# Move the layer-norm applications of the projection and routing phases from VectorE to ScalarE as scale-and-bias activations

A Trainium2 kernel in raw Bass, reviewed for correctness before it was run.

## The reference

~~~python
import numpy as np
import jax
import jax.numpy as jnp
def _softmax(x, axis=-1):
    return jax.nn.softmax(x, axis=axis)
def _gelu(x):
    return jax.nn.gelu(x, approximate=True)
def _silu(x):
    return jax.nn.silu(x)
def _sigmoid(x):
    return jax.nn.sigmoid(x)
def _layernorm(x, axis=-1, eps=1e-05):
    m = jnp.mean(x, axis=axis, keepdims=True)
    v = jnp.var(x, axis=axis, keepdims=True)
    return (x - m) / jnp.sqrt(v + eps)
def _scatter_add(tgt, idx, src, axis=0):
    return tgt.at[idx].add(src)
def _segment_sum(src, seg, n):
    return jax.ops.segment_sum(src, seg, n)
kernel_name = 'mk_seq_preln_d1_jaxref_r4_509993'
def setup_inputs(seed: int=0):
    np.random.seed(seed)
    _w = jnp.asarray
    def _L0_attn_setup():
        import jax, jax.numpy as jnp
        import numpy as np
        DIM = 256
        HEADS = 16
        HEAD_DIM = DIM // HEADS
        def apply_rope(x):
            B, S, H, D = x.shape
            half = D // 2
            freqs = 1.0 / 10000.0 ** (jnp.arange(half, dtype=jnp.float32) / half)
            pos = jnp.arange(S, dtype=jnp.float32)
            angles = pos[:, None] * freqs[None, :]
            sin = jnp.sin(angles)[None, :, None, :]
            cos = jnp.cos(angles)[None, :, None, :]
            x1, x2 = (x[..., :half], x[..., half:])
            return jnp.concatenate([x1 * cos - x2 * sin, x1 * sin + x2 * cos], axis=-1)
        key = jax.random.key(seed)
        ks = jax.random.split(key, 5)
        x = jax.random.normal(ks[0], (2, 512, DIM), dtype=jnp.float32)
        s = 1.0 / np.sqrt(DIM)
        qkv_w = jax.random.uniform(ks[1], (3 * DIM, DIM), minval=-s, maxval=s, dtype=jnp.float32)
        qkv_b = jax.random.uniform(ks[2], (3 * DIM,), minval=-s, maxval=s, dtype=jnp.float32)
        proj_w = jax.random.uniform(ks[3], (DIM, DIM), minval=-s, maxval=s, dtype=jnp.float32)
        proj_b = jax.random.uniform(ks[4], (DIM,), minval=-s, maxval=s, dtype=jnp.float32)
        return {'x': x, 'qkv_w': qkv_w, 'qkv_b': qkv_b, 'proj_w': proj_w, 'proj_b': proj_b}
    _L0_attn_in = _L0_attn_setup()
    def _L0_ffn_setup():
        import jax, jax.numpy as jnp
        import numpy as np
        E, D, F = (8, 256, 1024)
        B, S = (4, 512)
        def _layernorm(x, g, b, eps=1e-05):
            mu = jnp.mean(x, axis=-1, keepdims=True)
            var = jnp.var(x, axis=-1, keepdims=True)
            return (x - mu) * jax.lax.rsqrt(var + eps) * g + b
        key = jax.random.key(seed)
        ks = jax.random.split(key, 5)
        return {'input_features': jax.random.normal(ks[0], (B, S, D), jnp.float32), 'centroids': jax.random.normal(ks[1], (E, D), jnp.float32) * 0.1, 'ln_g': jnp.ones((E, D), jnp.float32), 'ln_b': jnp.zeros((E, D), jnp.float32), 'w1': jax.random.normal(ks[2], (E, F, D), jnp.float32) * (1.0 / np.sqrt(D).astype(np.float32)), 'b1': jnp.zeros((E, F), jnp.float32), 'w2': jax.random.normal(ks[3], (E, D, F), jnp.float32) * (1.0 / np.sqrt(F).astype(np.float32)), 'b2': jnp.zeros((E, D), jnp.float32)}
    _L0_ffn_in = _L0_ffn_setup()
    _d = {'L0_attn_x': _L0_attn_in['x'], 'L0_attn_qkv_w': _L0_attn_in['qkv_w'], 'L0_attn_qkv_b': _L0_attn_in['qkv_b'], 'L0_attn_proj_w': _L0_attn_in['proj_w'], 'L0_attn_proj_b': _L0_attn_in['proj_b'], 'L0_ffn_centroids': _L0_ffn_in['centroids'], 'L0_ffn_ln_g': _L0_ffn_in['ln_g'], 'L0_ffn_ln_b': _L0_ffn_in['ln_b'], 'L0_ffn_w1': _L0_ffn_in['w1'], 'L0_ffn_b1': _L0_ffn_in['b1'], 'L0_ffn_w2': _L0_ffn_in['w2'], 'L0_ffn_b2': _L0_ffn_in['b2']}
    _x0 = _d['L0_attn_x']
    _d['L0_attn_x'] = jax.random.normal(jax.random.fold_in(jax.random.key(seed), 1), (4, 1024, 256), dtype=_x0.dtype)
    del _x0
    return _d
def reference(L0_attn_x, L0_attn_qkv_w, L0_attn_qkv_b, L0_attn_proj_w, L0_attn_proj_b, L0_ffn_centroids, L0_ffn_ln_g, L0_ffn_ln_b, L0_ffn_w1, L0_ffn_b1, L0_ffn_w2, L0_ffn_b2):
    def _L0_attn_ref(x, qkv_w, qkv_b, proj_w, proj_b):
        import jax, jax.numpy as jnp
        import numpy as np
        DIM = 256
        HEADS = 16
        HEAD_DIM = DIM // HEADS
        def apply_rope(x):
            B, S, H, D = x.shape
            half = D // 2
            freqs = 1.0 / 10000.0 ** (jnp.arange(half, dtype=jnp.float32) / half)
            pos = jnp.arange(S, dtype=jnp.float32)
            angles = pos[:, None] * freqs[None, :]
            sin = jnp.sin(angles)[None, :, None, :]
            cos = jnp.cos(angles)[None, :, None, :]
            x1, x2 = (x[..., :half], x[..., half:])
            return jnp.concatenate([x1 * cos - x2 * sin, x1 * sin + x2 * cos], axis=-1)
        B, S, D = x.shape
        qkv = x @ qkv_w.T + qkv_b
        q, k, v = jnp.split(qkv, 3, axis=-1)
        q = q.reshape(B, S, HEADS, HEAD_DIM)
        k = k.reshape(B, S, HEADS, HEAD_DIM)
        v = v.reshape(B, S, HEADS, HEAD_DIM)
        q = apply_rope(q)
        k = apply_rope(k)
        scale = 1.0 / np.sqrt(HEAD_DIM)
        attn = jnp.einsum('bqhd,bkhd->bhqk', q, k) * scale
        mask = jnp.triu(jnp.ones((S, S), dtype=bool), k=1)
        attn = jnp.where(mask[None, None], -1000000000.0, attn)
        attn = jax.nn.softmax(attn, axis=-1)
        out = jnp.einsum('bhqk,bkhd->bqhd', attn, v).reshape(B, S, D)
        return out @ proj_w.T + proj_b
    def _L0_ffn_ref(input_features, centroids, ln_g, ln_b, w1, b1, w2, b2):
        import jax, jax.numpy as jnp
        import numpy as np
        E, D, F = (8, 256, 1024)
        B, S = (4, 512)
        def _layernorm(x, g, b, eps=1e-05):
            mu = jnp.mean(x, axis=-1, keepdims=True)
            var = jnp.var(x, axis=-1, keepdims=True)
            return (x - mu) * jax.lax.rsqrt(var + eps) * g + b
        Bf, Sf, Df = input_features.shape
        x = input_features.reshape(-1, Df)
        aff = x @ centroids.T
        assign = jnp.argmax(aff, axis=1)
        order = jnp.argsort(assign)
        xs = x[order]
        es = assign[order]
        alpha = jax.nn.sigmoid(jnp.take_along_axis(aff[order], es[:, None], axis=1))
        nE = centroids.shape[0]
        y = jnp.zeros_like(xs)
        for e in range(nE):
            h = _layernorm(xs, ln_g[e], ln_b[e])
            h = jax.nn.relu(h @ w1[e].T + b1[e])
            ye = xs + h @ w2[e].T + b2[e]
            y = y + jnp.where((es == e)[:, None], ye, 0.0)
        out_sorted = alpha * y + (1.0 - alpha) * xs
        inv = jnp.argsort(order)
        return out_sorted[inv].reshape(Bf, Sf, Df)
    x = L0_attn_x
    x = x + _L0_attn_ref(_layernorm(x, axis=-1), L0_attn_qkv_w, L0_attn_qkv_b, L0_attn_proj_w, L0_attn_proj_b)
    x = x + _L0_ffn_ref(_layernorm(x, axis=-1), L0_ffn_centroids, L0_ffn_ln_g, L0_ffn_ln_b, L0_ffn_w1, L0_ffn_b1, L0_ffn_w2, L0_ffn_b2)
    return x
_drawn_inputs = setup_inputs
def setup_inputs(seed=0):
    import zlib
    import numpy as np
    out = dict(_drawn_inputs(seed))
    spreads = {'L0_ffn_ln_g': (1.0, 0.2),
     'L0_ffn_ln_b': (0.0, 0.272),
     'L0_ffn_b1': (0.0, 0.268),
     'L0_ffn_b2': (0.0, 0.1)}
    factors = {}
    for name, (base, spread) in spreads.items():
        noise = np.random.default_rng([zlib.crc32(name.encode()), seed]).standard_normal(out[name].shape)
        drawn = base * np.exp(spread * noise) if base else spread * noise
        out[name] = jnp.asarray(drawn.astype(out[name].dtype))
    for name, factor in factors.items():
        out[name] = (out[name] * factor).astype(out[name].dtype)
    return out
~~~

## The kernel before

This version passed the check below.

Parts that the change does not touch are left out, as marked.

~~~python
import concourse.bass as bass
from concourse import mybir
from contextlib import ExitStack
F32 = mybir.dt.float32
BF16 = mybir.dt.bfloat16
I32 = mybir.dt.int32
U32 = mybir.dt.uint32
ALU = mybir.AluOpType
ACT = mybir.ActivationFunctionType
AX = mybir.AxisListType
P = 128
BATCH, SEQ, DIM = 4, 1024, 256
HEADS, HD = 16, 16
NTOK = BATCH * SEQ
NT = NTOK // P
DC = DIM // P
NE, FF = 8, 1024
FC = FF // P
QH = 4
QB = HEADS // QH
NQ = BATCH * QB
KB = SEQ // P
QW = 512
NSPLIT = 3
SROWS = 6 * HD
RS = 3
RR = 4
MROWS = 3
NEG = -1.0e30
EPS = 1e-5
NSLOT = (NTOK + NE * (P - 1)) // P
REGION = NTOK + P
DUMMY_ROW = NE * REGION
PAYW = 2 * DIM + 2
WCOLS = DC * FF + FC * DIM
EARLY = 5
C_ID, C_MASK, C_LT, C_IOTA, C_RIOTA, C_IOTAP, C_BLK, C_SLOT, C_ID32, C_END = (
    0, 128, 256, 384, 392, 400, 401, 433, 472, 504)
class Step:
    def __init__(self, const, reg=None, unroll=1):
        self.const, self.reg, self.unroll = const, reg, unroll
    def __add__(self, k):
# ... lines 43 to 59 left out
def wait(eng, sem, step, per=1, plus=0, alone=None):
    if step.reg is None:
        if per * step.const + plus > 0:
            eng.wait_ge(sem, per * step.const + plus)
    else:
        assert per * step.const + plus > 0
        eng.wait_ge(sem, step.reg * (per * step.unroll) + (per * step.const + plus))
        if alone is not None:
            eng.sem_inc(alone, 1)
def wait_dma(eng, sems, step, count=1, alone=None):
    n = len(sems)
    slot = step.ring(n)
    if step.reg is None:
        eng.wait_ge(sems[slot], 16 * count * (step.const // n + 1))
    else:
        eng.wait_ge(sems[slot], step.reg * (16 * count * step.unroll // n) + 16 * count * (step.const // n + 1))
        if alone is not None:
            eng.sem_inc(alone, 1)
def program(nc, x, w_qkv, b_qkv, w_proj, b_proj, cent, w_exp, cols, b2, consts, rope, out):
    ctx = ExitStack()
    with ctx:
        def sem(name):
            return ctx.enter_context(nc.semaphore(name))
        def dram(name, shape, dt):
            return nc.dram_tensor(name, shape, dt, kind="Internal").ap()
# ... lines 85 to 87 left out
        arena = ctx.enter_context(nc.sbuf_tensor("arena", [P, NE * WCOLS], F32))
# ... lines 89 to 91 left out
        cst = ctx.enter_context(nc.sbuf_tensor("cst", [P, C_END], F32))
        ident = cst[:, C_ID:C_ID + P]
        identb = ctx.enter_context(nc.sbuf_tensor("eps_ones", [P, 2], F32))
        eps = identb[:, 0:1]
        slot_tab = ctx.enter_context(nc.sbuf_tensor("slot_tab", [1, 2, NSLOT], I32))
# ... lines 97 to 100 left out
        wp = ctx.enter_context(nc.sbuf_tensor("w_proj", [P, DC, DIM], F32))
        bp = ctx.enter_context(nc.sbuf_tensor("b_proj", [P, DIM], F32))
        ct = ctx.enter_context(nc.sbuf_tensor("centroids", [P, DC, NE], F32))
        ot = ctx.enter_context(nc.sbuf_tensor("o_tiles", [P, RR, DIM], F32))
        ost = ctx.enter_context(nc.sbuf_tensor("out_normed", [P, KB, QH * HD], F32))
# ... lines 106 to 116 left out
        with nc.sbuf_tensor("q_stack", [SROWS + MROWS, RS, QH, SEQ], BF16) as qs, \
                nc.sbuf_tensor("k_stack", [SROWS + MROWS, RS, QH, SEQ], BF16) as ks:
# ... lines 119 to 124 left out
        col = ctx.enter_context(nc.sbuf_tensor("ffn_columns", [P, NE, 2 * DC + FC], F32))
        b2r = ctx.enter_context(nc.sbuf_tensor("ffn_bias2", [P, NE * DIM], F32))
# ... lines 127 to 139 left out
def phase_project(nc, x, w_qkv, b_qkv, consts, rope, parts_d, arena, v_all, cst, ident, eps,
                  qs, ks, s_stk, s_st, s_cst, started, gate):
    with ExitStack() as ctx:
        def sb(name, shape, dt=F32):
            return ctx.enter_context(nc.sbuf_tensor("A_" + name, shape, dt))
        def ps(name, shape, dt=F32):
            return ctx.enter_context(nc.psum_tensor("A_" + name, shape, dt))
        def sem(name):
            return ctx.enter_context(nc.semaphore("A_" + name))
        R = 4
# ... lines 150 to 157 left out
        rp = sb("rope_tab", [P, KB, 2 * HD])
        xt = early(DIM)
        z = early(DIM)
        zt = early(DC * P).rearrange("p r (c n) -> p r c n", c=DC)
        qk = early(2 * DIM)
        t2 = early(2 * DIM)
        rot = early(2 * DIM)
        res = early(2 * DIM)
        pt = early(4 * NSPLIT * P // 2).rearrange("p r n -> p (r n)").bitcast(BF16).rearrange(
            "p (c j r n) -> p c j r n", c=4, j=NSPLIT, r=R)
        st = sb("st", [P, R, 6])
        mv = sb("mv", [P, R, 2])
        sd = sb("sd", [P, R, 2])
        ps_z = [ps(f"ps_z{i}", [P, DC * P]) for i in range(2)]
        ps_qk = [ps(f"ps_qk{i}", [P, 2 * DIM]) for i in range(2)]
        ps_v = [ps(f"ps_v{i}", [P, DIM]) for i in range(2)]
        ps_r = [ps(f"ps_r{i}", [P, 4 * P]) for i in range(2)]
        s_x = [sem(f"x_loaded{i}") for i in range(R)]
        s_wl = sem("weights_loaded")
        s_var = sem("variance")
        s_ones = sem("ones_preset")
        s_sd = sem("sqrt")
        s_bs = sem("bn_stats")
        s_rs = sem("reciprocal")
        s_z = sem("z_ready")
        s_tz = sem("z_transposed")
        s_zt = sem("zt_ready")
        s_mm = sem("projected")
        s_qk = sem("qk_biased")
        s_v = sem("v_biased")
        s_t1 = sem("cos_product")
        s_t2 = sem("sin_product")
        s_rot = sem("rotated")
        s_tr = sem("rotated_transposed")
# ... lines 192 to 197 left out
        with nc.Block() as block:
            @block.sync
            def _(sp):
# ... lines 201 to 204 left out
                def load(T):
                    if T.within(NT):
                        wait(sp, s_z, T, 1, 1 - R, alone=gate)
                        sp.dma_start(xt[:, T.ring(R), :], x[bass.ds(T.value() * P, P), :]).then_inc(s_x[T.ring(R)], 16)
                for k in range(2):
                    load(Step(k))
                def emit(n):
                    load(n + 5)
                    T = n + -4
                    if T.within(NT) and T.ring(2) == 1:
                        wait(sp, s_p3, T, 1, 1, alone=gate)
                        r = T.ring(R)
                        for c in range(4):
                            kind, rows = c // 2, slice((c % 2) * P, (c % 2) * P + P)
                            sp.dma_start(
                                parts_d[kind, :, rows, bass.ds((T + -1).value() * P, 2 * P)].rearrange("j p n -> p j n"),
                                pt[:, c, :, r - 1:r + 1, :].rearrange("p j t n -> p j (t n)")).then_inc(s_st[r], 16)
                    if n.reg is None and n.const == 27:
                        for i in range(R):
                            sp.wait_ge(s_st[i], 64 * (KB // R))
# ... lines 225 to 227 left out
            def _(act):
                act.wait_ge(started, 1)
                def emit(n):
                    T = n + 1
                    if T.within(NT):
                        r = T.ring(R)
                        wait(act, s_tz, T, 1, 1)
                        wait(act, s_mm, T, 1, 1 - R)
                        act.activation(zt[:, r, :, :].rearrange("p c n -> p (c n)"), ps_z[r % 2][:, :], ACT.Copy).then_inc(s_zt, 1)
                    T = n + -4
                    if T.within(NT):
                        r = T.ring(R)
                        wait(act, s_r1, T, 1, 1)
                        act.activation(pt[:, :, 1, r, :], res[:, r, :].rearrange("p (c n) -> p c n", c=4),
                                       ACT.Copy).then_inc(s_p2, 1)
                    T = n + 3
                    if T.within(NT):
                        r = T.ring(R)
                        wait(act, s_var, T, 1, 1)
                        act.activation(sd[:, r, 0:1], mv[:, r, 1:2], ACT.Sqrt, bias=eps).then_inc(s_sd, 1)
                    T = n + -3
                    if T.within(NT):
                        r = T.ring(R)
                        wait(act, s_tr, T, 1, 1)
                        if T.reg is not None or T.const >= R:
                            wait_dma(act, s_st, T + -R, 4)
                        act.activation(pt[:, :, 0, r, :], ps_r[r % 2][:, :].rearrange("p (c n) -> p c n", c=4),
# ... lines 255 to 257 left out
            def _(dve):
# ... lines 259 to 261 left out
                def emit(n):
                    T = n + -4
                    if T.within(NT):
                        r = T.ring(R)
                        wait(dve, s_p1, T, 1, 1)
                        dve.tensor_tensor(res[:, r, :].rearrange("p (c n) -> p c n", c=4),
                                          ps_r[r % 2][:, :].rearrange("p (c n) -> p c n", c=4),
                                          pt[:, :, 0, r, :], ALU.subtract).then_inc(s_r1, 1)
                    T = n + 2
                    if T.within(NT):
                        r = T.ring(R)
                        wait(dve, s_sd, T, 1, 1)
                        dve.reciprocal(sd[:, r, 1:2], sd[:, r, 0:1]).then_inc(s_rs, 1)
                    T = n + -1
                    if T.within(NT):
                        r = T.ring(R)
                        wait(dve, s_mm, T, 1, 1)
                        wait(dve, s_rot, T, 1, 1 - R)
                        dve.tensor_tensor(qk[:, r, :], ps_qk[r % 2][:, :], bq[:, 0:2 * DIM], ALU.add).then_inc(s_qk, 1)
                    T = n + 2
                    if T.within(NT):
                        r = T.ring(R)
                        wait(dve, s_rs, T, 1, 1)
                        wait(dve, s_tz, T, 1, 1 - R)
                        dve.tensor_scalar(z[:, r, :], xt[:, r, :], mv[:, r, 0:1], sd[:, r, 1:2],
                                          ALU.subtract, ALU.mult).then_inc(s_z, 1)
                    T = n + 3
                    if T.within(NT):
                        r = T.ring(R)
                        wait_dma(dve, s_x, T)
                        dve.bn_stats(st[:, r, :], xt[:, r, :]).then_inc(s_bs, 1)
                    T = n + -1
                    if T.within(NT):
                        r = T.ring(R)
                        dve.tensor_tensor(v_all[:, bass.ds(T.value(), 1), :].rearrange("p a n -> p (a n)"),
                                          ps_v[r % 2][:, :], bq[:, 2 * DIM:3 * DIM], ALU.add).then_inc(s_v, 1)
                    T = n + 3
                    if T.within(NT):
                        r = T.ring(R)
                        wait(dve, s_bs, T, 1, 1, alone=gate)
                        dve.bn_aggr(mv[:, r, :], st[:, r, :]).then_inc(s_var, 1)
                    T = n + -2
                    if T.within(NT):
# ... lines 305 to 308 left out
                    T = n + -1
                    if T.within(NT):
# ... lines 311 to 314 left out
                        dve.tensor_tensor(rot[:, r, :].rearrange("p (h d) -> p h d", d=HD),
                                          qk[:, r, :].rearrange("p (h d) -> p h d", d=HD), cos, ALU.mult).then_inc(s_t1, 1)
                steps(dve, emit)
            @block.gpsimd
            def _(pool):
                pool.memset(ks[SROWS:SROWS + MROWS, :, :, :], 1.0).then_inc(s_ones, 1)
                pool.wait_ge(s_ones, 1)
                def emit(n):
                    T = n + -1
                    if T.within(NT):
# ... lines 325 to 329 left out
                        for s in range(2):
                            sin = rp[:, bass.ds(T.value() % KB, 1), HD + s * HD // 2:HD + (s + 1) * HD // 2]
                            pool.tensor_tensor(dst[:, :, s, :], src[:, :, 1 - s, :],
                                               sin.to_broadcast([P, 2 * HEADS, HD // 2]), ALU.mult).then_inc(s_t2, 1)
                    T = n + -4
                    if T.within(NT):
                        r = T.ring(R)
                        wait(pool, s_p2, T, 1, 1, alone=gate)
                        pool.tensor_tensor(pt[:, :, 2, r, :], res[:, r, :].rearrange("p (c n) -> p c n", c=4),
                                           pt[:, :, 1, r, :], ALU.subtract).then_inc(s_p3, 1)
                steps(pool, emit)
            @block.tensor
            def _(pe):
                pe.wait_ge(s_cst, 16)
                pe.wait_ge(s_wl, 48)
                def emit(n):
                    T = n + 1
                    if T.within(NT):
                        r = T.ring(R)
                        wait(pe, s_z, T, 1, 1)
                        wait(pe, s_zt, T, 1, -1)
                        for c in range(DC):
                            mm = pe.transpose(ps_z[r % 2][:, c * P:(c + 1) * P], z[:, r, c * P:(c + 1) * P], ident)
                        mm.then_inc(s_tz, 1)
                    T = n + -3
                    if T.within(NT):
# ... lines 356 to 361 left out
                    T = n
# ... lines 363 to 373 left out
def phase_attention(nc, w_exp, s_w, parts_d, att_d, v_all, arena, spare, cst, ident, qs, ks, s_stk, s_st,
                    ost, s_os, load_first, gate):
    with ExitStack() as ctx:
        def sb(name, shape, dt=F32):
            return ctx.enter_context(nc.sbuf_tensor("B_" + name, shape, dt))
        def ps(name, shape, dt=F32):
            return ctx.enter_context(nc.psum_tensor("B_" + name, shape, dt))
        def sem(name):
            return ctx.enter_context(nc.semaphore("B_" + name))
        R = RS
        SUB = KB + KB // 2
        LATE = 4
        NBLK = KB * (KB + 1) // 2
# ... lines 387 to 430 left out
        UNITS = len(quad_banks) // 2
        MAXT, OUTT = "maxima transposed", "output transposed"
# ... lines 433 to 439 left out
        ITEMS = len(plan)
        assert ITEMS == UNITS + 2 and ITEMS % 2 == 0
        def present(i, item):
            Q = i if item == MAXT else i + -1 if item == OUTT else i + 1
# ... lines 444 to 463 left out
        with nc.Block() as block:
            @block.sync
            def _(sp):
# ... lines 467 to 472 left out
                def emit(n):
# ... lines 474 to 480 left out
                    Q = n + 2
                    if (Q.within(NQ)) and not (Q.reg is None and Q.const < 2):
                        load(Q)
                    Q = n + -1
# ... lines 485 to 492 left out
            def _(pool):
                pool.memset(vq[:, :, :, :, :], 1.0).then_inc(s_vone, 1)
                pool.wait_ge(s_vone, 1)
                def emit(i):
# ... lines 497 to 502 left out
                    Q = i + 1
# ... lines 504 to 510 left out
                    for k in range(SUB):
                        if k == 1 and i.within(NQ):
                            wait_free(pool, i, MAXT, alone=gate)
                            pool.tensor_copy(nm[:, 1, :], nr[:, :]).then_inc(s_n2, 1)
                            wait(pool, s_n2, i, 1, 1, alone=gate)
                            pool.tensor_tensor(nm[:, 2, :], nr[:, :], nm[:, 1, :], ALU.subtract).then_inc(s_n3, 1)
                        Q, s = sub_at(i, k)
                        if Q.within(NQ) and s in diag:
# ... lines 519 to 526 left out
            def _(act):
                def emit(i):
                    for k in range(SUB):
# ... lines 530 to 533 left out
                        for h in range(QH):
# ... lines 535 to 537 left out
                            act.activation(pr[:, s % 2, h, 0:QW - off], ps_s[(QH * s + h) % R][:, 0:QW - off],
                                           ACT.Exp, scale=scale).then_inc(s_e, 1)
                        if s > 0 and s - 1 in ends or s == 0:
                            QE, ce = (Q, 0) if s > 0 else (Q + -1, 1)
# ... lines 542 to 552 left out
            def _(dve):
                dve.tensor_copy(idb[:, :], ident).then_inc(s_ones, 1)
                dve.tensor_copy(tri[:, :], cst[:, C_MASK:C_MASK + P]).then_inc(s_ones, 1)
                def emit(i):
                    for k, slot, item in plan:
                        Q = present(i, item)
                        if Q is None:
                            continue
                        src = buffer(i, item)
                        wait_full(dve, i, item, alone=gate if item not in (MAXT, OUTT) else None)
                        if item == MAXT:
                            wait(dve, s_row, i, 16 * MROWS, 0)
                            dve.tensor_scalar(nm[:, 0, :], src[0:QH * KB, 0, 0:P], -1.0, None, ALU.mult).then_inc(s_n1, 1)
                            wait(dve, s_n1, i, 1, 1)
                            dve.scalar_tensor_tensor(out=nr[:, :], in0=src[0:QH * KB, 0, 0:P], scalar=-1.0, in1=nm[:, 0, :],
                                                     op0=ALU.mult, op1=ALU.subtract).then_inc(s_free, 1)
                        elif item == OUTT:
                            view = src[:, :, :].rearrange("p c (g d) -> p (c g) d", d=32)
# ... lines 571 to 573 left out
                            dve.tensor_tensor(ost[:, :, :].rearrange("p t (h d) -> p (t h) d", h=QH), view[:, :, 0:HD],
                                              rec[:, Q.ring(R), :].unsqueeze(2).to_broadcast([P, KB * QH, HD]), ALU.mult).then_inc(s_free, 1)
                        else:
                            dve.tensor_reduce(bmx[:, Q.ring(R), :, :].rearrange("p h b -> p (h b)")[:, 8 * item:8 * item + 8],
# ... lines 578 to 587 left out
            def _(pe):
                pe.wait_ge(s_ones, 2)
                def put_item(i, k, slot):
                    for item in [e[2] for e in plan if e[0] == k and e[1] == slot]:
                        Q = present(i, item)
# ... lines 593 to 655 left out
def phase_route(nc, x, pay_d, w_exp, cols, b2, arena, cst, ident, eps, slot_tab, col, b2r,
                wp, bp, ct, ot, s_wl, s_o, load_o_tile, s_os, gate):
    with ExitStack() as ctx:
        def sb(name, shape, dt=F32):
            return ctx.enter_context(nc.sbuf_tensor("C_" + name, shape, dt))
        def ps(name, shape, dt=F32):
            return ctx.enter_context(nc.psum_tensor("C_" + name, shape, dt))
        def sem(name):
            return ctx.enter_context(nc.semaphore("C_" + name))
        R = RR
        xt = sb("xt", [P, R, DIM])
        oT = sb("oT", [P, R, DC, P])
        zT = sb("zT", [P, R, DC, P])
        x2 = sb("x2", [P, R, DIM])
        z = sb("z", [P, R, DIM])
        pay = sb("pay", [P, R, PAYW])
        st = sb("st", [P, R, 2, 6])
        mv = sb("mv", [P, R, 2, 2])
        sd = sb("sd", [P, R, 2, 2])
        top = sb("top", [P, R, 8])
        ge = sb("ge", [P, R, NE])
        pick = sb("pick", [P, R, NE])
        pm = sb("pm", [P, R, 1])
        hot = sb("hot", [P, R, NE], BF16)
        hotf = sb("hotf", [P, R, NE])
        seen = sb("seen", [P, NE])
        rank = sb("rank", [P, R, NE])
        posf = sb("posf", [P, R, 2])
# ... lines 684 to 701 left out
        s_xb = sem("x_biased")
        s_to = sem("o_transposed")
        s_ot = sem("oT_ready")
        s_pj = sem("projected")
        s_x2 = sem("x2")
        s_b1 = sem("bn_stats1")
        s_r1 = sem("reciprocal1")
        s_b2 = sem("bn_stats2")
        s_r2 = sem("reciprocal2")
        s_v1 = sem("var1")
        s_d1 = sem("sqrt1")
        s_z = sem("z_ready")
        s_v2 = sem("var2")
        s_d2 = sem("sqrt2")
        s_zz = sem("zz_ready")
        s_tz = sem("z_transposed")
        s_zt = sem("zT_ready")
        s_af = sem("affinity")
        s_hot = sem("one_hot")
# ... lines 721 to 724 left out
        s_b = sem("base_ready")
        s_sc = [sem(f"scattered{i}") for i in range(R)]
        s_pi = sem("pad_rows_found")
        s_late = sem("late_expert_loaded")
# ... lines 729 to 734 left out
        with nc.Block() as block:
            @block.sync
            def _(sp):
                def load_o(T):
                    if T.within(NT) and (T.reg is not None or T.const >= R):
                        wait(sp, s_to, T, 1, 1 - R, alone=gate)
                        load_o_tile(sp, T)
                def load_x(T):
                    if T.within(NT):
                        r = T.ring(R)
                        wait(sp, s_x2, T, 1, 1 - R, alone=gate)
                        sp.dma_start(xt[:, r, :], x[bass.ds(T.value() * P, P), :]).then_inc(s_x[r], 16)
                load_x(Step(0))
                sp.wait_ge(s_os, 16 * NQ)
# ... lines 749 to 764 left out
            def _(pool):
                pool.memset(padrow[:, :], 0.0).then_inc(s_pad0, 1)
                pool.wait_ge(s_wl, 48)
                def emit(n):
                    T = n + -6
                    if T.within(NT):
                        r = T.ring(R)
                        wait(pool, s_ps, T, 1, 1, alone=gate)
                        wait(pool, s_zz, T, 1, 1, alone=gate)
                        wait(pool, s_b, T, 2, 2, alone=gate)
                        pool.indirect_dma_start(pay_d[:, :], bass.IndirectOffsetOnAxis(ap=posi[:, r, :].bitcast(U32), axis=0),
                                                pay[:, r, :], None).then_inc(s_sc[r], 16)
                    T = n + 1
                    if T.within(NT):
                        r = T.ring(R)
                        wait_dma(pool, s_x, T, alone=gate)
                        pool.tensor_tensor(xt[:, r, :], xt[:, r, :], bp[:, :], ALU.add).then_inc(s_xb, 1)
                    T = n + -3
                    if T.within(NT):
                        r = T.ring(R)
                        wait(pool, s_z, T, 1, 1, alone=gate)
                        if T.reg is not None or T.const >= R:
                            wait_dma(pool, s_sc, T + -R, alone=gate)
                        pool.tensor_tensor(pay[:, r, DIM:2 * DIM], x2[:, r, :], z[:, r, :], ALU.add).then_inc(s_b, 1)
                        pool.tensor_copy(pay[:, r, 2 * DIM + 1:2 * DIM + 2].bitcast(I32),
                                         cst[:, bass.ds(T.value() + C_ID32, 1)].bitcast(I32)).then_inc(s_b, 1)
                steps(pool, emit)
# ... lines 792 to 796 left out
                for i in range(R):
                    pool.wait_ge(s_sc[i], 16 * (NT // R))
            @block.scalar
            def _(act):
                def emit(n):
                    T = n + 2
# ... lines 803 to 807 left out
                    T = n + -2
                    if T.within(NT):
                        r = T.ring(R)
                        wait(act, s_tz, T, 1, 1)
                        wait(act, s_af, T, 1, 1 - R)
                        act.activation(zT[:, r, :, :].rearrange("p c n -> p (c n)"), ps_z[:, :], ACT.Copy).then_inc(s_zt, 1)
                    T = n
                    if T.within(NT):
                        r = T.ring(R)
                        wait(act, s_v1, T, 1, 1)
                        act.activation(sd[:, r, 0, 0:1], mv[:, r, 0, 1:2], ACT.Sqrt, bias=eps).then_inc(s_d1, 1)
                    T = n + -1
                    if T.within(NT):
                        r = T.ring(R)
                        wait(act, s_v2, T, 1, 1)
                        act.activation(sd[:, r, 1, 0:1], mv[:, r, 1, 1:2], ACT.Sqrt, bias=eps).then_inc(s_d2, 1)
                steps(act, emit)
            @block.vector
            def _(dve):
                dve.tensor_copy(lt[:, 0, :], cst[:, C_LT:C_LT + P]).then_inc(s_pre, 1)
                dve.memset(lt[:, 1, :], 1.0).then_inc(s_pre, 1)
                dve.tensor_scalar(seen[:, :], cst[:, C_IOTA:C_IOTA + NE], float(REGION), None, ALU.mult).then_inc(s_pre, 1)
                dve.wait_ge(s_pad0, 1)
                dve.tensor_copy(padrow[:, 2 * DIM + 1:2 * DIM + 2].bitcast(I32),
                                cst[:, C_IOTAP + 0:C_IOTAP + 1].bitcast(I32)).then_inc(s_pre, 1)
                dve.wait_ge(s_wl, 48)
                def emit(n):
                    T = n
                    if T.within(NT):
# ... lines 837 to 839 left out
                        wait(dve, s_b, T, 2, -2 * R + 1)
                        dve.tensor_tensor(x2[:, r, :], ps_p[r % 2][:, :], xt[:, r, :], ALU.add).then_inc(s_x2, 1)
                    T = n + -4
                    if T.within(NT):
# ... lines 844 to 846 left out
                    T = n + -1
                    if T.within(NT):
                        r = T.ring(R)
                        wait(dve, s_d1, T, 1, 1)
                        dve.reciprocal(sd[:, r, 0, 1:2], sd[:, r, 0, 0:1]).then_inc(s_r1, 1)
                    T = n
                    if T.within(NT):
                        r = T.ring(R)
                        wait(dve, s_x2, T, 1, 1)
                        dve.bn_stats(st[:, r, 0, :], x2[:, r, :]).then_inc(s_b1, 1)
                    T = n + -4
                    if T.within(NT):
                        r = T.ring(R)
                        wait(dve, s_ge, T, 5, 1)
                        dve.tensor_scalar(ge[:, r, :], ps_a[r % 2][:, :], top[:, r, 0:1], None, ALU.is_ge).then_inc(s_ge, 1)
                    T = n + -1
                    if T.within(NT):
                        r = T.ring(R)
                        wait(dve, s_r1, T, 1, 1)
                        wait(dve, s_tz, T, 1, 1 - R)
                        dve.tensor_scalar(z[:, r, :], x2[:, r, :], mv[:, r, 0, 0:1], sd[:, r, 0, 1:2],
                                          ALU.subtract, ALU.mult).then_inc(s_z, 1)
                    T = n
                    if T.within(NT):
                        r = T.ring(R)
                        wait(dve, s_b1, T, 1, 1, alone=gate)
                        dve.bn_aggr(mv[:, r, 0, :], st[:, r, 0, :]).then_inc(s_v1, 1)
                    T = n + -4
                    if T.within(NT):
                        r = T.ring(R)
                        wait(dve, s_ge, T, 5, 2)
                        dve.tensor_tensor(pick[:, r, :], ge[:, r, :], cst[:, C_RIOTA:C_RIOTA + NE], ALU.mult).then_inc(s_ge, 1)
                    T = n + -1
                    if T.within(NT):
                        r = T.ring(R)
                        wait(dve, s_z, T, 1, 1)
                        dve.bn_stats(st[:, r, 1, :], z[:, r, :]).then_inc(s_b2, 1)
                    T = n + -4
                    if T.within(NT):
                        r = T.ring(R)
                        wait(dve, s_ge, T, 5, 3)
                        dve.tensor_reduce(pm[:, r, :], pick[:, r, :], AX.X, ALU.max).then_inc(s_ge, 1)
                    T = n + -5
                    if T.within(NT):
                        r = T.ring(R)
                        wait(dve, s_rk, T, 1, 1)
                        wait(dve, s_sn, T, 1, 0)
                        dve.tensor_tensor(rank[:, r, :], ps_k[:, 0, :], seen[:, :], ALU.add).then_inc(s_rs, 1)
                    T = n + -1
                    if T.within(NT):
                        r = T.ring(R)
                        wait(dve, s_b2, T, 1, 1, alone=gate)
                        dve.bn_aggr(mv[:, r, 1, :], st[:, r, 1, :]).then_inc(s_v2, 1)
                    T = n + -4
                    if T.within(NT):
                        r = T.ring(R)
                        wait(dve, s_ge, T, 5, 4)
                        dve.tensor_scalar(hot[:, r, :], cst[:, C_RIOTA:C_RIOTA + NE], pm[:, r, :], None, ALU.is_equal).then_inc(s_hot, 1)
                        dve.tensor_scalar(hotf[:, r, :], cst[:, C_RIOTA:C_RIOTA + NE], pm[:, r, :], None, ALU.is_equal).then_inc(s_ge, 1)
                    T = n + -3
                    if T.within(NT):
                        r = T.ring(R)
                        wait(dve, s_d2, T, 1, 1)
                        dve.reciprocal(sd[:, r, 1, 1:2], sd[:, r, 1, 0:1]).then_inc(s_r2, 1)
                    T = n + -5
                    if T.within(NT):
                        r = T.ring(R)
                        wait(dve, s_rs, T, 3, 1)
                        wait(dve, s_ge, T, 5, 5, alone=gate)
                        dve.tensor_tensor_reduce(pick[:, r, :], rank[:, r, :], hotf[:, r, :], 1.0, 0.0, ALU.mult, ALU.add,
                                                 posf[:, r, 0:1]).then_inc(s_rs, 1)
                        dve.tensor_tensor(seen[:, :], ps_k[:, 1, :], seen[:, :], ALU.add).then_inc(s_sn, 1)
                    T = n + -3
                    if T.within(NT):
                        r = T.ring(R)
                        wait(dve, s_r2, T, 1, 1)
                        if T.reg is not None or T.const >= R:
                            wait_dma(dve, s_sc, T + -R)
                        dve.tensor_scalar(pay[:, r, 0:DIM], z[:, r, :], mv[:, r, 1, 0:1], sd[:, r, 1, 1:2],
                                          ALU.subtract, ALU.mult).then_inc(s_zz, 1)
                    T = n + -5
                    if T.within(NT):
                        r = T.ring(R)
                        wait(dve, s_rs, T, 3, 2)
                        dve.tensor_copy(pay[:, r, 2 * DIM:2 * DIM + 1], top[:, r, 0:1]).then_inc(s_rs, 1)
                        dve.tensor_copy(posi[:, r, :], posf[:, r, 0:1]).then_inc(s_ps, 1)
                steps(dve, emit)
                link = [0]
                def chain(ins):
# ... lines 936 to 943 left out
                chain(dve.scalar_tensor_tensor(out=cnt[:, :], in0=cst[:, C_IOTA:C_IOTA + NE], scalar=-float(REGION), in1=seen[:, :],
                                               op0=ALU.mult, op1=ALU.add))
                chain(dve.tensor_tensor(more[:, :, :], cnt[:, :].unsqueeze(2).to_broadcast([P, NE, NT]),
                                        cst[:, C_BLK:C_BLK + NT].unsqueeze(1).to_broadcast([P, NE, NT]), ALU.is_gt))
# ... lines 948 to 950 left out
                for d in (1, 2, 4):
                    chain(dve.tensor_copy(ns[:, b, 0:d], ns[:, a, 0:d]))
                    chain(dve.tensor_tensor(ns[:, b, d:NE], ns[:, a, d:NE], ns[:, a, 0:NE - d], ALU.add))
                    a, b = b, a
                chain(dve.tensor_tensor(ns[:, 3, :], ns[:, a, :], ns[:, 0, :], ALU.subtract))
                chain(dve.tensor_scalar(ns[:, 3, :], ns[:, 3, :], -float(P), None, ALU.mult))
                chain(dve.scalar_tensor_tensor(out=ns[:, 3, :], in0=cst[:, C_IOTA:C_IOTA + NE], scalar=float(REGION),
                                               in1=ns[:, 3, :], op0=ALU.mult, op1=ALU.add))
                slots = cst[0:1, C_SLOT:C_SLOT + NSLOT]
                by_slot = slots.unsqueeze(2).to_broadcast([1, NSLOT, NE])
                chain(dve.tensor_tensor(tab[:, :, :], by_slot, ns[0:1, a, :].unsqueeze(1).to_broadcast([1, NSLOT, NE]), ALU.is_ge))
                chain(dve.tensor_reduce(es[:, 0, :], tab[:, :, :], AX.X, ALU.add))
                chain(dve.tensor_tensor(tab[:, :, :], es[:, 0, :].unsqueeze(2).to_broadcast([1, NSLOT, NE]),
                                        cst[0:1, C_IOTA:C_IOTA + NE].unsqueeze(1).to_broadcast([1, NSLOT, NE]), ALU.is_equal))
                chain(dve.tensor_tensor(tab2[:, :, :], tab[:, :, :], ns[0:1, 3, :].unsqueeze(1).to_broadcast([1, NSLOT, NE]), ALU.mult))
                chain(dve.tensor_reduce(es[:, 1, :], tab2[:, :, :], AX.X, ALU.add))
                chain(dve.tensor_scalar(es[:, 2, :], es[:, 0, :], float(NE), None, ALU.is_lt))
# ... lines 968 to 973 left out
            def _(pe):
                pe.wait_ge(s_wl, 48)
                pe.wait_ge(s_pre, 4)
                def emit(n):
                    T = n + -5
# ... lines 979 to 984 left out
                    T = n + -3
# ... lines 986 to 992 left out
                    T = n + 2
# ... lines 994 to 1000 left out
                    T = n + -2
                    if T.within(NT):
                        r = T.ring(R)
                        wait(pe, s_z, T, 1, 1)
                        wait(pe, s_zt, T, 1, 0)
                        for c in range(DC):
                            mm = pe.transpose(ps_z[:, c * P:(c + 1) * P], z[:, r, c * P:(c + 1) * P], ident)
                        mm.then_inc(s_tz, 1)
                    T = n + 1
                    if T.within(NT):
# ... lines 1011 to 1017 left out
def phase_ffn(nc, pay_d, arena, ident, slot_tab, col, b2r, out, gate):
    with ExitStack() as ctx:
        def sb(name, shape, dt=F32):
            return ctx.enter_context(nc.sbuf_tensor("D_" + name, shape, dt))
        def ps(name, shape, dt=F32):
            return ctx.enter_context(nc.psum_tensor("D_" + name, shape, dt))
        def sem(name):
            return ctx.enter_context(nc.semaphore("D_" + name))
# ... lines 1026 to 1055 left out
        with nc.Block() as block:
            @block.sync
            def _(sp):
# ... lines 1059 to 1066 left out
                def emit(n):
                    load_zz(n + 2)
                    S = n
# ... lines 1070 to 1076 left out
            def _(pool):
                def emit(n):
                    S = n + -1
# ... lines 1080 to 1087 left out
            def _(act):
                def emit(n):
                    S = n
# ... lines 1091 to 1095 left out
                    S = n + 1
                    if S.within(NSLOT):
                        e1 = expert(act, S)
                        wait(act, s_tx, S, 1, 1)
                        for c in range(DC):
                            act.activation(xT[:, c, :], ps_x[:, c, :], ACT.Identity,
                                           bias=col[:, bass.ds(e1, 1), DC + c], scale=col[:, bass.ds(e1, 1), c]).then_inc(s_xt, 1)
                    S = n
                    if S.within(NSLOT):
                        wait(act, s_th, S, 2, 1)
                        wait(act, s_m2, S, 1, 0)
                        for c in range(FC // 2):
                            act.activation(hr[:, c, :], ps_t[0][:, c, :], ACT.Relu,
                                           bias=col[:, bass.ds(e, 1), 2 * DC + c]).then_inc(s_r[0], 1)
                        wait_dma(act, s_tl, S)
                        wait(act, s_res, S, 1, -1)
                        act.activation(al[:, S.ring(2), 0:1], tail[:, S.ring(2), DIM:DIM + 1], ACT.Exp, scale=-1.0).then_inc(s_ex, 1)
                steps(act, emit)
            @block.vector
            def _(dve):
                def emit(n):
                    S = n
# ... lines 1118 to 1121 left out
                    S = n + -1
                    if S.within(NSLOT):
# ... lines 1124 to 1134 left out
                        dve.scalar_tensor_tensor(out=res[:, S.ring(2), :], in0=y[:, :], scalar=al[:, S.ring(2), 2:3],
                                                 in1=tail[:, S.ring(2), 0:DIM],
                                                 op0=ALU.mult, op1=ALU.add).then_inc(s_res, 1)
                    S = n
                    if S.within(NSLOT):
# ... lines 1140 to 1147 left out
            def _(pe):
                def emit(n):
                    S = n
# ... lines 1151 to 1161 left out
                    S = n + 1
# ... lines 1163 to 1168 left out
                    S = n + -1
# ... lines 1170 to 1178 left out
                    S = n
# ... lines 1180 to 1188 left out
def kernel(**inputs):
# ... lines 1190 to 1228 left out
    args = [nc.dram_tensor("in_" + k, a.shape, mybir.dt.from_np(a.dtype), kind="ExternalInput").ap() for k, a in arrays.items()]
    out = nc.dram_tensor("out", (NTOK, DIM), F32, kind="ExternalOutput").ap()
# ... lines 1231 to 1234 left out
~~~

## The change

The change takes three full-width normalisation passes off VectorE: one in the projection phase and two in the routing phase. VectorE now computes only a per-row shift, −mean·rstd, into a third column of `sd`. ScalarE applies `Identity(scale*x + bias)` to the 256-wide row. New semaphores `s_nb`, `s_n1` and `s_n2` hand the shift over, and the second statistics of the routing phase move one trip later so that VectorE need not wait in the same trip for the row ScalarE produces.

~~~diff
--- before.py
+++ after.py
@@ -166,9 +166,9 @@
         pt = early(4 * NSPLIT * P // 2).rearrange("p r n -> p (r n)").bitcast(BF16).rearrange(
             "p (c j r n) -> p c j r n", c=4, j=NSPLIT, r=R)
         st = sb("st", [P, R, 6])
         mv = sb("mv", [P, R, 2])
-        sd = sb("sd", [P, R, 2])
+        sd = sb("sd", [P, R, 3])
         ps_z = [ps(f"ps_z{i}", [P, DC * P]) for i in range(2)]
         ps_qk = [ps(f"ps_qk{i}", [P, 2 * DIM]) for i in range(2)]
         ps_v = [ps(f"ps_v{i}", [P, DIM]) for i in range(2)]
         ps_r = [ps(f"ps_r{i}", [P, 4 * P]) for i in range(2)]
@@ -178,8 +178,9 @@
         s_ones = sem("ones_preset")
         s_sd = sem("sqrt")
         s_bs = sem("bn_stats")
         s_rs = sem("reciprocal")
+        s_nb = sem("shift")
         s_z = sem("z_ready")
         s_tz = sem("z_transposed")
         s_zt = sem("zt_ready")
         s_mm = sem("projected")
@@ -239,8 +240,15 @@
                         r = T.ring(R)
                         wait(act, s_r1, T, 1, 1)
                         act.activation(pt[:, :, 1, r, :], res[:, r, :].rearrange("p (c n) -> p c n", c=4),
                                        ACT.Copy).then_inc(s_p2, 1)
+                    T = n + 2
+                    if T.within(NT):
+                        r = T.ring(R)
+                        wait(act, s_nb, T, 1, 1)
+                        wait(act, s_tz, T, 1, 1 - R)
+                        act.activation(z[:, r, :], xt[:, r, :], ACT.Identity, bias=sd[:, r, 2:3],
+                                       scale=sd[:, r, 1:2]).then_inc(s_z, 1)
                     T = n + 3
                     if T.within(NT):
                         r = T.ring(R)
                         wait(act, s_var, T, 1, 1)
@@ -281,11 +289,10 @@
                     T = n + 2
                     if T.within(NT):
                         r = T.ring(R)
                         wait(dve, s_rs, T, 1, 1)
-                        wait(dve, s_tz, T, 1, 1 - R)
-                        dve.tensor_scalar(z[:, r, :], xt[:, r, :], mv[:, r, 0:1], sd[:, r, 1:2],
-                                          ALU.subtract, ALU.mult).then_inc(s_z, 1)
+                        dve.scalar_tensor_tensor(out=sd[:, r, 2:3], in0=mv[:, r, 0:1], scalar=-1.0, in1=sd[:, r, 1:2],
+                                                 op0=ALU.mult, op1=ALU.mult).then_inc(s_nb, 1)
                     T = n + 3
                     if T.within(NT):
                         r = T.ring(R)
                         wait_dma(dve, s_x, T)
@@ -670,9 +677,9 @@
         z = sb("z", [P, R, DIM])
         pay = sb("pay", [P, R, PAYW])
         st = sb("st", [P, R, 2, 6])
         mv = sb("mv", [P, R, 2, 2])
-        sd = sb("sd", [P, R, 2, 2])
+        sd = sb("sd", [P, R, 2, 3])
         top = sb("top", [P, R, 8])
         ge = sb("ge", [P, R, NE])
         pick = sb("pick", [P, R, NE])
         pm = sb("pm", [P, R, 1])
@@ -707,8 +714,10 @@
         s_b1 = sem("bn_stats1")
         s_r1 = sem("reciprocal1")
         s_b2 = sem("bn_stats2")
         s_r2 = sem("reciprocal2")
+        s_n1 = sem("shift1")
+        s_n2 = sem("shift2")
         s_v1 = sem("var1")
         s_d1 = sem("sqrt1")
         s_z = sem("z_ready")
         s_v2 = sem("var2")
@@ -818,8 +827,23 @@
                         act.activation(sd[:, r, 0, 0:1], mv[:, r, 0, 1:2], ACT.Sqrt, bias=eps).then_inc(s_d1, 1)
                     T = n + -1
                     if T.within(NT):
                         r = T.ring(R)
+                        wait(act, s_n1, T, 1, 1)
+                        wait(act, s_tz, T, 1, 1 - R)
+                        act.activation(z[:, r, :], x2[:, r, :], ACT.Identity, bias=sd[:, r, 0, 2:3],
+                                       scale=sd[:, r, 0, 1:2]).then_inc(s_z, 1)
+                    T = n + -3
+                    if T.within(NT):
+                        r = T.ring(R)
+                        wait(act, s_n2, T, 1, 1)
+                        if T.reg is not None or T.const >= R:
+                            wait_dma(act, s_sc, T + -R)
+                        act.activation(pay[:, r, 0:DIM], z[:, r, :], ACT.Identity, bias=sd[:, r, 1, 2:3],
+                                       scale=sd[:, r, 1, 1:2]).then_inc(s_zz, 1)
+                    T = n + -2
+                    if T.within(NT):
+                        r = T.ring(R)
                         wait(act, s_v2, T, 1, 1)
                         act.activation(sd[:, r, 1, 0:1], mv[:, r, 1, 1:2], ACT.Sqrt, bias=eps).then_inc(s_d2, 1)
                 steps(act, emit)
             @block.vector
@@ -862,11 +886,10 @@
                     T = n + -1
                     if T.within(NT):
                         r = T.ring(R)
                         wait(dve, s_r1, T, 1, 1)
-                        wait(dve, s_tz, T, 1, 1 - R)
-                        dve.tensor_scalar(z[:, r, :], x2[:, r, :], mv[:, r, 0, 0:1], sd[:, r, 0, 1:2],
-                                          ALU.subtract, ALU.mult).then_inc(s_z, 1)
+                        dve.scalar_tensor_tensor(out=sd[:, r, 0, 2:3], in0=mv[:, r, 0, 0:1], scalar=-1.0, in1=sd[:, r, 0, 1:2],
+                                                 op0=ALU.mult, op1=ALU.mult).then_inc(s_n1, 1)
                     T = n
                     if T.within(NT):
                         r = T.ring(R)
                         wait(dve, s_b1, T, 1, 1, alone=gate)
@@ -875,9 +898,9 @@
                     if T.within(NT):
                         r = T.ring(R)
                         wait(dve, s_ge, T, 5, 2)
                         dve.tensor_tensor(pick[:, r, :], ge[:, r, :], cst[:, C_RIOTA:C_RIOTA + NE], ALU.mult).then_inc(s_ge, 1)
-                    T = n + -1
+                    T = n + -2
                     if T.within(NT):
                         r = T.ring(R)
                         wait(dve, s_z, T, 1, 1)
                         dve.bn_stats(st[:, r, 1, :], z[:, r, :]).then_inc(s_b2, 1)
@@ -891,9 +914,9 @@
                         r = T.ring(R)
                         wait(dve, s_rk, T, 1, 1)
                         wait(dve, s_sn, T, 1, 0)
                         dve.tensor_tensor(rank[:, r, :], ps_k[:, 0, :], seen[:, :], ALU.add).then_inc(s_rs, 1)
-                    T = n + -1
+                    T = n + -2
                     if T.within(NT):
                         r = T.ring(R)
                         wait(dve, s_b2, T, 1, 1, alone=gate)
                         dve.bn_aggr(mv[:, r, 1, :], st[:, r, 1, :]).then_inc(s_v2, 1)
@@ -919,12 +942,10 @@
                     T = n + -3
                     if T.within(NT):
                         r = T.ring(R)
                         wait(dve, s_r2, T, 1, 1)
-                        if T.reg is not None or T.const >= R:
-                            wait_dma(dve, s_sc, T + -R)
-                        dve.tensor_scalar(pay[:, r, 0:DIM], z[:, r, :], mv[:, r, 1, 0:1], sd[:, r, 1, 1:2],
-                                          ALU.subtract, ALU.mult).then_inc(s_zz, 1)
+                        dve.scalar_tensor_tensor(out=sd[:, r, 1, 2:3], in0=mv[:, r, 1, 0:1], scalar=-1.0, in1=sd[:, r, 1, 1:2],
+                                                 op0=ALU.mult, op1=ALU.mult).then_inc(s_n2, 1)
                     T = n + -5
                     if T.within(NT):
                         r = T.ring(R)
                         wait(dve, s_rs, T, 3, 2)
~~~

## The check

The check is the build for the chip, then a run in the instruction-level simulator with its race detector on. The run must end, and the outputs must be finite and agree with the reference within bounds. The ways it can end:

A. it passes
B. a data race: two accesses to the same memory (SBUF, PSUM or DRAM) that nothing orders, a PSUM bank conflict among them
C. a semaphore race: a wait that different increments can meet, or an increment or clear that is not ordered with a wait and can change what the wait sees
D. deadlock or hang: instructions wait on each other for ever, whether the build finds the cycle, the simulator stops, or the run times out
E. NaN or inf turns up in an output or on the way
F. wrong values: finite, but they differ from the reference by more than the check allows
G. a read of memory that was never written or still holds another tile's data, or an access out of bounds
H. the build refuses the kernel: no space, an operand or instruction that the hardware rules do not allow, or a check of the builder such as low-precision accumulation
I. the chip stops the program with an error

## The review, before the run

**Numerics and operands.** `x*r + (-m*r)` equals `(x-m)*r` up to fp32 rounding. ScalarE computes func(scale·in+bias), so the operand roles are right. `ACT.Identity` with pointer bias and scale is already used in the FFN phase. A register wait in front of `scalar_tensor_tensor` is already used in attention. `sd` grows by a few bytes per partition, and three semaphores are added. Safe.

**Projection phase.**
- `xt`: the load waits for `s_z` of T−4. That now follows bn_stats → aggr → sqrt → reciprocal → `s_nb` → ScalarE, so both readers are covered.
- `z`: ScalarE keeps `wait(act, s_tz, T, 1, 1 - R)`.
- `sd`, `mv`: rewritten only after the new `xt` tile arrives, hence after z(T−4).
- VectorE loses its `s_tz` wait. Its visible PSUM reads wait on `s_mm` or `s_p1`, so nothing visible needs `s_tz`.
- Trip order: ScalarE z(n+2) needs `s_nb` from VectorE trip n, which needs sqrt(n+2) from ScalarE trip n−1. No cycle.

**Routing phase, order of trips.** ScalarE trip n waits for VectorE trip n (`s_n1`, `s_v1`, `s_v2`, `s_n2`). VectorE trip n waits only for ScalarE trip n−1 (`s_d1` n−1, `s_z` n−2, `s_d2` n−3). PE's z transpose (n−2) needs z from ScalarE trip n−1. No cycle.

**Routing phase, buffers.**
- `x2`: rewriting waits for `s_b` of T−4. Pool reached that after `s_z`, so ScalarE's read is finished.
- `z`: ScalarE's rewrite follows `s_n1`(T), which follows x2(T)'s `s_b` wait. That covers Pool's read; bn_stats2(T−4) finished on VectorE earlier, and PE is covered by `s_tz`.
- `z` into zz on ScalarE: ordered through `s_z` → bn_stats2 → … → `s_n2`.
- `sd[:, r, 1, :]`: recip2(T) follows x2(T+3), whose `s_b` came after Pool waited for `s_zz`(T−4).
- `pay[:, r, 0:DIM]`: ScalarE now carries `wait_dma(act, s_sc, T + -R)`. Safe for those columns.

**Least trusted: VectorE's remaining writes into the scatter's source.** VectorE still runs, at T = n−5, `dve.tensor_copy(pay[:, r, 2 * DIM:2 * DIM + 1], top...)` and `dve.tensor_copy(posi[:, r, :], ...)`. The scatter of T−4 reads both buffers. Neither copy has its own `s_sc` wait. The removed `wait_dma(dve, s_sc, T + -R)`, two trips earlier, was also their protection, so an indirect order is needed.

- T ≤ 27: x2(min(T+5, 31)) waits for `s_b`. In the steady state the value is 2T+3, which is Pool's add for T+1. Pool had already waited for scatter T−4. For T=27, x2(31) needs 55, which is Pool's add(27), after scatter 23. Covered.
- T = 28, 29, 30: x2 has ended. recip2(30) waits for sqrt2(30), which follows zz(29) and therefore scatters 24 and 25 on ScalarE. recip2(31), in trip 34, waits for sqrt2(31), which follows zz(30) and scatter 26. That covers 24, 25 and 26.
- T = 31, trip 36: scatter 27 (slot 3) must be finished. ScalarE waits for it only before zz(31) in its trip 34, and no sqrt2 follows. VectorE never waits on `s_zz`. Pool's add(31) waits for scatter 27, but no x2 consumes that `s_b`. VectorE's last foreign waits are `s_af`(31) and `s_rk`(31). Through PE these reach back only to `s_zt`(31), issued in ScalarE trip 33 before even zz(30).

So nothing visible orders the last tile's writes of `pay[:, 3, 512]` and `posi[:, 3, :]` after the DMA of scatter 27, which reads `pay[:, 3, :]`. In time the DMA has probably finished about three trips earlier, so the values would likely be right. A detector working from semaphore order should still report it. The DMA page of the Trainium skill says the completion semaphore is the ordering an author has.

The remaining doubts are a hidden wait in the omitted lines, or a detector that looks only at overlap in time.

Chances: A 27, B 64, C 2, D 2, E 0.5, F 2, G 1, H 1, I 0.5.

Forecast: B.

## The result

The version failed with a data race.

~~~text
RaceCondition: Single-core race (core 0)
WRITE(C_pay) without proper synchronization with prior op READ(C_pay) that updates C_scattered3 to 112, but this WRITE only waited on C_scattered3 >= 96. The prior op is SDMA packets on SWDGE queue 0 (qPoolDynamic) engines 0,1,2,3,4,5,6,7,8,9,10,11,12,13,14,15 (#32 on engine 0).
Prior Instruction I-7290 :  PL DMACopy out=[dt.float32@payload_set:[[514, 33920], [1, 514]]] in=[dt.float32@C_pay_set+1542:[[2056, 128], [1, 514]], dt.uint32@C_posi_set+3:[[4, 128], [1, 1]], R[Pool_last_index_7288]] queue=qPoolDynamic mode=Copy oob_is_err=True cce_op=AluOpType.bypass single_packet=False ant_dge_precooked=False  update:S[C_scattered3]+=16
Current Instruction I-8628 : DVE TensorCopy wait:S[C_position_chain]>=95 out=[dt.float32@C_pay_set+2054:[[2056, 128], [1, 1]]] in=[dt.float32@C_top_set+24:[[32, 128], [1, 1]]]  update:S[C_position_chain]++1
~~~

## The repair

A later version passed the same check. Against the failing version:

~~~diff
--- before.py
+++ after.py
@@ -943,18 +943,20 @@
                     if T.within(NT):
                         r = T.ring(R)
                         wait(dve, s_r2, T, 1, 1)
                         dve.scalar_tensor_tensor(out=sd[:, r, 1, 2:3], in0=mv[:, r, 1, 0:1], scalar=-1.0, in1=sd[:, r, 1, 1:2],
                                                  op0=ALU.mult, op1=ALU.mult).then_inc(s_n2, 1)
                     T = n + -5
                     if T.within(NT):
                         r = T.ring(R)
                         wait(dve, s_rs, T, 3, 2)
+                        if T.reg is not None or T.const >= R:
+                            wait_dma(dve, s_sc, T + -R)
                         dve.tensor_copy(pay[:, r, 2 * DIM:2 * DIM + 1], top[:, r, 0:1]).then_inc(s_rs, 1)
                         dve.tensor_copy(posi[:, r, :], posf[:, r, 0:1]).then_inc(s_ps, 1)
                 steps(dve, emit)
                 link = [0]
                 def chain(ins):
                     link[0] += 1
                     ins.then_inc(s_end, 1)
                     dve.wait_ge(s_end, link[0])
                 dve.wait_ge(s_sn, NT)
~~~

## Why

**The fault.** The scatter of tile T−4 reads the whole row `pay[:, r, :]` and the indices `posi[:, r, :]`. In trip T+5 (`T = n + -5`), VectorE rewrites column 512 of the first and all of the second:

`dve.tensor_copy(pay[:, r, 2 * DIM:2 * DIM + 1], top[:, r, 0:1]).then_inc(s_rs, 1)`
`dve.tensor_copy(posi[:, r, :], posf[:, r, 0:1]).then_inc(s_ps, 1)`

Neither copy has its own wait on the scatter. Before the change they needed none. The `T = n + -3` block of VectorE held `wait_dma(dve, s_sc, T + -R)` for the normalised columns. That wait came two trips earlier in the same queue, so it also covered these copies.

The change moved the wait to ScalarE together with the normalisation. ScalarE's wait protects ScalarE's write of columns 0 to 255. Pool keeps its own wait for its columns. VectorE's remaining writer lost its guard.

**The arithmetic of the message.** The reported copy waits for `C_position_chain` >= 95. `wait(dve, s_rs, T, 3, 2)` gives 3·31 + 2 = 95, so T = 31, slot 3, trip 36. The write offset 2054 is 3·514 + 512, which is column 512 of slot 3.

The prior read starts at 1542 = 3·514 and takes the count to 112 = 16·7. The seventh scatter on slot 3 (tiles 3, 7, 11, 15, 19, 23, 27) is tile 27's. VectorE was known to be behind 96 only, which is tile 23's scatter.

**Why only the end of the loop.** Other chains still order most tiles.
- While `x2` runs, its `wait(dve, s_b, T, 2, -2 * R + 1)` puts VectorE behind a Pool add that waited for a late enough scatter. The last one, x2(31), needs 62 − 7 = 55, which is Pool's add of tile 27, behind scatter 23. That fits the 96 in the message.
- For tiles 28 to 30, the second square root follows ScalarE's `s_zz` work in ScalarE order, so the second reciprocals of tiles 30 and 31 carry scatters 24 to 26.
- Scatter 27 is awaited by ScalarE before the `s_zz` activation of tile 31 in trip 34, and by Pool before its add of tile 31. Nothing shown carries either one back to VectorE before trip 36.

**The repair.** The two added lines put `wait_dma(dve, s_sc, T + -R)` directly before the copies, guarded for the first R tiles. For T = 31 it waits on `s_sc[3]` for 16·(27 // 4 + 1) = 112, exactly the missing count. This is a cure: the full completion count of the scatter now precedes the write. The `posi` copy follows in the same queue and is covered as well. Every changed line of the repair belongs to this fix, and the normalisation stays on ScalarE.

**Not settled.** The report names only the `pay` copy. Whether the detector would also have reported the `posi` copy on its own is not shown. No run shows whether the DMA was actually still reading when the copy ran, or whether any value came out wrong.

## On a chip

It could do harm if scatter 27 ran late: column 512 of its payload could carry tile 31's value, and indices read late could send rows to the wrong place. The code leaves about three trips between issuing that scatter and the copies, so the timing may usually hide it, and no chip run is shown. This rests on the code and on the Trainium skill's DMA page, by which only the full completion count tells that a transfer is finished.

## The review in hindsight

The review was right, down to the instruction. The deciding step was to ask what else the removed wait had protected: "The removed `wait_dma(dve, s_sc, T + -R)`, two trips earlier, was also their protection, so an indirect order is needed."

It then looked for that indirect order tile by tile instead of stopping at the steady state. The count "x2(31) needs 55, which is Pool's add(27), after scatter 23" matches the 96 in the report. Its finding for T = 31, trip 36, scatter 27 on slot 3, matches the 112.

A check of middle tiles alone would have closed the suspicion wrongly, because `s_b` orders those. The review named the `pay` copy that the tool reported, and also the `posi` copy that the repair covers. One safe verdict gives a reason that runs out in the last trips: for `sd[:, r, 1, :]` it cites x2(T+3), which does not exist for T = 29 to 31. There the order comes from the second square root that the second reciprocal waits for, which ScalarE issues after zz(T−1).

## What to carry to other kernels

When a write moves to another engine and its wait moves with it, list every later instruction on the old engine that touches the same buffer, or others read by the same DMA. An in-order queue may have let one wait guard them all. If an indirect chain still seems to give the order, follow it through the last trips, where some stages have stopped issuing and no longer carry it. A direct wait on the DMA's full count before the write does not depend on such chains.
